# A change to a kernel

A Trainium2 kernel in raw Bass. Each change is traced through the code before it is run; then its result is given, and at the end why.

## The inputs

From the reference program:

~~~python
kernel_name = 'mk_adaln_d1_jaxref_r4_0bc225'
~~~

The reference program's inputs, by name, type and shape:

~~~text
L0_attn_x: float32 [8, 2048, 256]
L0_attn_w_qkv: float32 [256, 1536]
L0_attn_b_qkv: float32 [1536]
L0_attn_w_fc: float32 [512, 256]
L0_attn_b_fc: float32 [256]
L0_attn_gamma: float32 [256]
L0_attn_beta: float32 [256]
L0_ffn_W_r: float32 [256, 256]
L0_ffn_W_k: float32 [256, 256]
L0_ffn_W_v: float32 [256, 256]
L0_ffn_mu_r: float32 [256]
L0_ffn_mu_k: float32 [256]
L0_c: float32 [8, 256]
L0_wmod: float32 [256, 1536]
~~~

## The kernel

This version passes the check below. Parts that the changes do not touch are left out, as marked.

~~~python
from contextlib import ExitStack
import concourse.bass as bass
from concourse import mybir
F32 = mybir.dt.float32
F32R = mybir.dt.float32r
ALU = mybir.AluOpType
ACT = mybir.ActivationFunctionType
AX = mybir.AxisListType.X
P = 128
def adaln_block(nc, x, w_qkv, b_qkv, w_fc, b_fc, gamma, beta, w_r, w_k, w_v, mu_r, mu_k, c, wmod, out):
    B, L, D = x.shape
    HD = w_fc.shape[0]
    DX = 64
    H = HD // DX
    KD = D // P
    NP = H // 2
    CT = 512
    CH = L // CT
    NT = CT // P
    LAST = D - 1
    QK = 2 * HD
    SM_SCALE = float(DX) ** -0.5
    EPS_LN, EPS_ATT = 1e-5, 1e-6
# ... lines 24 to 26 left out
    with ExitStack() as ctx:
        def sb(name, shape):
            return ctx.enter_context(nc.sbuf_tensor(name, shape, F32))
        def part(name, shape):
            return ctx.enter_context(nc.sbuf_tensor(name, shape, F32R))
        def bank(name):
            return ctx.enter_context(nc.psum_tensor(name, [P, 512], F32))
        def sem(name):
            return ctx.enter_context(nc.semaphore(name))
# ... lines 36 to 60 left out
        scratch = nc.dram_tensor("row_scratch", [B, 5 * D + QK], F32)
        rows = sb("rows", [P, 4, D])
# ... lines 63 to 90 left out
        x2 = sb("x2", [P, CH, NT, D])
# ... lines 92 to 106 left out
        NR = 5 * D + QK
        CB, CA, QB, GB = 0, D, 2 * D, 2 * D + QK
# ... lines 109 to 141 left out
        row8_stored = sem("row8_stored")
        gates_loaded = sem("gates_loaded")
        ca_loaded = sem("ca_loaded")
        edge_loaded = sem("edge_loaded")
        now_ready = sem("now_ready")
        now_step = sem("now_step")
        prep_step = sem("prep_step")
# ... lines 149 to 175 left out
        att_done = sem("att_done")
# ... lines 177 to 180 left out
        x2_ready = sem("x2_ready")
# ... lines 182 to 195 left out
        k_done = sem("k_done")
# ... lines 197 to 203 left out
        ro_ready = sem("ro_ready")
        y_ready = sem("y_ready")
        y_stored = [sem(f"y_stored{s}") for s in range(2)]
        def wait_past(eng, semaphore, count):
            if not isinstance(count, int) or count > 0:
                eng.wait_ge(semaphore, count)
        block = ctx.enter_context(nc.Block())
        @block.sync
        def _(sp):
            def load_x(b, j):
                sp.dma_start(x_in[:, j], x_v[b, j]).then_inc(x_loaded[j], 16)
            def load_ca(b):
                src = scratch[b, CA:CA + D].partition_broadcast(P)
                sp.dma_start(rows[:, 3], src).then_inc(ca_loaded, 16)
                sp.dma_start(wqk_aug[P - 1:P, KD - 1, :], scratch[b, QB:QB + QK].unsqueeze(0)).then_inc(edge_loaded, 16)
                sp.dma_start(res[P - 1:P, KD - 1, :], scratch[b, CB:CB + D].unsqueeze(0)).then_inc(edge_loaded, 16)
            def load_gates(b):
                src = scratch[b, GB:GB + 3 * D].partition_broadcast(P)
                sp.dma_start(rows[:, 0:3].rearrange("p r d -> p (r d)"), src).then_inc(gates_loaded, 16)
            def next_x(b, j):
                sp.wait_ge(z_ready, CH * (b - 1) + j + 1)
                sp.wait_ge(xb_ready, CH * (b - 1) + j + 1)
                load_x(b, j)
            def next_ca(b):
                sp.wait_ge(m_ready, b)
                sp.wait_ge(wv_ready, b)
                load_ca(b)
            def next_gates(b):
                sp.wait_ge(xb_ready, CH * b)
                sp.wait_ge(now_ready, b)
                load_gates(b)
            def store_y(b, j):
                sp.wait_ge(y_ready, CH * b + j + 1)
                sp.dma_start(out_v[b, j], y[:, j % 2]).then_inc(y_stored[j % 2], 16)
            def row_steps(b):
                next_ca(b + 1)
                next_gates(b + 1)
                next_x(b + 2, 0)
                next_x(b + 2, 1)
                next_x(b + 2, 2)
                store_y(b, 0)
                next_x(b + 2, 3)
                for j in range(1, CH):
                    store_y(b, j)
            wmod_v = wmod.rearrange("(k p) n -> p k n", p=P)
            sp.dma_start(c_sb, c).then_inc(c_loaded, 16)
            load_x(0, 0)
            sp.dma_start(wmod_sb[:, :, 0:2 * D], wmod_v[:, :, 0:2 * D]).then_inc(wmod_a_loaded, 16)
            load_x(0, 1)
            load_x(0, 2)
            sp.dma_start(wmod_sb[:, :, 2 * D:6 * D], wmod_v[:, :, 2 * D:6 * D]).then_inc(wmod_b_loaded, 16)
            load_x(0, 3)
            for n, w in enumerate((w_r, w_k, w_v)):
                sp.dma_start(w_ffn[:, n], w.rearrange("(k p) n -> p k n", p=P)).then_inc(ffn_loaded, 16)
            sp.wait_ge(row8_a_ready, 1)
            sp.dma_start(scratch[:, 0:GB], row8[:, 0:GB]).then_inc(row8_stored, 16)
            sp.wait_ge(row8_stored, 16)
            load_ca(0)
            sp.wait_ge(row8_b_ready, 1)
            sp.dma_start(scratch[:, GB:NR], row8[:, GB:NR]).then_inc(row8_stored, 16)
            sp.wait_ge(row8_stored, 32)
            load_gates(0)
            for j in range(CH):
                next_x(1, j)
            row_steps(0)
            with sp.Fori(1, B - 2) as b:
                row_steps(b)
            next_ca(B - 1)
            next_gates(B - 1)
            for b in (B - 2, B - 1):
                for j in range(CH):
                    store_y(b, j)
            for s in range(2):
                sp.wait_ge(y_stored[s], 16 * B * CH // 2)
        @block.gpsimd
        def _(pool):
# ... lines 280 to 313 left out
            def rstd_a(b, j):
                layernorm_factors(CH * b + j, st_a[:, j], ag_a[:, j], st_a_done, ag_a_step, rs_a_ready, EPS_LN)
            def rstd_2(b, j):
                i, ag = CH * b + j, ag_2[:, j % 2]
                layernorm_factors(i, st_2[:, j % 2], ag, st_2_done, ag_2_step, rs_2_step, EPS_LN)
                nc.gpsimd.tensor_tensor(ag[:, 0], ag[:, 3], minus_one[:], ALU.mult).then_inc(rs_2_step, 1)
                pool.wait_ge(rs_2_step, 2 * i + 2)
                nc.gpsimd.tensor_tensor(ag[:, 1], ag[:, 0], ag[:, 7], ALU.mult).then_inc(rs_2_ready, 1)
            def rstd_o(b, j):
                i, s = CH * b + j, j % 2
                pool.wait_ge(ssq_ready, i + 1)
                nc.gpsimd.tensor_tensor(ve_o[:, s], ssq[:, s], eps_att[:], ALU.add).then_inc(ve_o_done, 1)
                pool.wait_ge(ve_o_done, i + 1)
                nc.gpsimd.tensor_tensor(rs_o[:, s], ve_o[:, s], neg_half[:], ALU.pow).then_inc(rs_o_ready, 1)
            def make_xb(b, j, first=False):
                pool.wait_ge(x_loaded[j], 16 * (b + 1))
                pool.wait_ge(gates_loaded, 16 * (b + 1))
                if not first:
                    pool.wait_ge(x2_ready, CH * (b - 1) + j + 1)
                nc.gpsimd.tensor_tensor(xb[:, j], x_in[:, j], rows[:, 1].unsqueeze(1).to_broadcast([P, NT, D]),
                                        ALU.add).then_inc(xb_ready, 1)
            def prep_wv(b):
                pool.wait_ge(ca_loaded, 16 * (b + 1))
                wait_past(pool, m_ready, b)
                nc.gpsimd.tensor_tensor(wv_aug[:], wv_t[:], rows[:, 3].unsqueeze(1).to_broadcast([P, NP, D]),
                                        ALU.mult).then_inc(wv_step, 1)
                pool.wait_ge(wv_step, 2 * b + 1)
                nc.gpsimd.tensor_tensor(wv_aug[:, :, 0:LAST], wv_aug[:, :, 0:LAST],
                                        wv_aug[:, :, LAST:D].to_broadcast([P, NP, LAST]), ALU.subtract).then_inc(wv_step, 1)
                pool.wait_ge(wv_step, 2 * b + 2)
                nc.gpsimd.tensor_copy(wv_aug[:, :, LAST], vb_col[:, :, b]).then_inc(wv_ready, 1)
            def low_xk(b, j):
                i = CH * b + j
                pool.wait_ge(xk_hi_ready, i + 1)
                nc.gpsimd.tensor_tensor(xk_lo[:], xk, xk_hi[:].bitcast(F32), ALU.subtract).then_inc(xk_lo_ready, 1)
            def add_y(b, j):
                i, s = CH * b + j, j % 2
                pool.wait_ge(ro_ready, 2 * i + 2)
                nc.gpsimd.tensor_tensor(y[:, s], y[:, s], x2[:, j], ALU.add).then_inc(y_ready, 1)
            def row_steps(b, near, far):
                n = b + 1
                rstd_o(b, 0)
                rstd_2(b, 0)
                rstd_o(b, 1)
                if near:
                    make_xb(n, 0)
                rstd_2(b, 1)
                rstd_o(b, 2)
                low_xk(b, 0)
                if near:
                    make_xb(n, 1)
                rstd_2(b, 2)
                if near:
                    make_xb(n, 2)
                rstd_o(b, 3)
                low_xk(b, 1)
                add_y(b, 0)
                rstd_2(b, 3)
                if near:
                    make_xb(n, 3)
                if far:
                    rstd_a(n + 1, 0)
                    rstd_a(n + 1, 1)
                low_xk(b, 2)
                if near:
                    prep_wv(n)
                add_y(b, 1)
                if far:
                    rstd_a(n + 1, 2)
                    rstd_a(n + 1, 3)
                low_xk(b, 3)
                add_y(b, 2)
                add_y(b, 3)
            build_constants()
            for j in range(CH):
                rstd_a(0, j)
# ... lines 390 to 393 left out
                make_xb(0, j, first=True)
            for j in range(CH):
                rstd_a(1, j)
            row_steps(0, True, True)
            with pool.Fori(1, B - 2) as b:
                row_steps(b, True, True)
            row_steps(B - 2, True, False)
            row_steps(B - 1, False, False)
        @block.scalar
        def _(act):
            def load_weights():
                act.dma_start(wqkv_sb[:], w_qkv.rearrange("(k p) n -> p k n", p=P)).then_inc(wqkv_loaded, 16)
                act.dma_start(bqk8, b_qkv[0:QK].partition_broadcast(B)).then_inc(bias_loaded, 16)
                act.dma_start(bfc8, b_fc.partition_broadcast(B)).then_inc(bias_loaded, 16)
            def load_more():
                with nc.allow_non_contiguous_dma(reason="three short vectors onto partitions"):
                    act.dma_start(bv_col[:], b_qkv[QK:3 * HD].rearrange("(n p) -> p n", p=P)).then_inc(small_loaded, 16)
                    act.dma_start(mu_col[:, 0], mu_r.rearrange("(k p) -> p k", p=P)).then_inc(small_loaded, 16)
                    act.dma_start(mu_col[:, 1], mu_k.rearrange("(k p) -> p k", p=P)).then_inc(small_loaded, 16)
                act.dma_start(wqk_last[:], w_qkv[LAST, 0:QK].partition_broadcast(P)).then_inc(small_loaded, 16)
                act.dma_start(gamma8, gamma.partition_broadcast(B)).then_inc(small_loaded, 16)
                act.dma_start(beta8, beta.partition_broadcast(B)).then_inc(small_loaded, 16)
                act.dma_start(wfc_c[:], w_fc.rearrange("(n p) d -> p n d", p=P)).then_inc(wfc_loaded, 16)
            def tanh_c():
                act.wait_ge(c_turned, 1)
                nc.scalar.activation(th_c[:], work[0][:, 0:KD * B], ACT.Tanh, scale=0.5).then_inc(c_tanh, 1)
            def copy_weights(first, dsts):
                for n, (dst, src) in enumerate(dsts):
                    act.wait_ge(w_turned, first + n + 1)
                    nc.scalar.activation(dst.rearrange("p a d -> p (a d)"), src[:], ACT.Copy).then_inc(w_copied, 1)
            def copy_z_t(b, j):
                i = CH * b + j
                for h in range(KD):
                    act.wait_ge(z_turned, 2 * i + h + 1)
                    nc.scalar.activation(z_t[:, j, h], tr[h][:], ACT.Copy).then_inc(z_t_ready, 1)
            def copy_gram(b):
                act.wait_ge(z_used, CH * (b + 1))
                nc.scalar.activation(g_sb[:, 0], gram[:, 0:D], ACT.Copy)
                nc.scalar.activation(g_sb[:, 1, P:D], gram[:, D:D + P], ACT.Copy).then_inc(g_up_ready, 1)
            def copy_gram_low(b):
                act.wait_ge(gram_turned, b + 1)
                nc.scalar.activation(g_sb[:, 1, 0:P], gram[:, D + P:2 * D], ACT.Copy).then_inc(g_ready, 1)
            def copy_gq(b):
                for m in range(KD):
                    act.wait_ge(gq_done, 2 * b + m + 1)
                    nc.scalar.activation(gq[:, m], att[m][:], ACT.Copy).then_inc(gq_ready, 1)
            def exps(b):
                act.wait_ge(s_dif_ready, b + 1)
                nc.scalar.activation(s_exp[:], s_dif[:], ACT.Exp, scale=SM_SCALE).then_inc(exp_done, 1)
            def copy_pv(b):
                for g in range(2):
                    act.wait_ge(pv_done, 2 * b + g + 1)
                    nc.scalar.activation(pv_t[:, 2 * g:2 * g + 2].rearrange("p n d -> p (n d)"), att[g][:],
                                         ACT.Copy).then_inc(pv_ready, 1)
            def squares(b, j):
                i, s = CH * b + j, j % 2
                for t in range(NT):
                    if t % 2 == 0:
                        act.wait_ge(att_done, 2 * i + t // 2 + 1)
                    sq = nc.scalar.activation(x2[:, j, t], att[t // 2][:, (t % 2) * D:(t % 2 + 1) * D], ACT.Square,
                                              scale=float(D) ** -0.5, accum_out=ssq[:, s, t:t + 1])
                sq.then_inc(ssq_ready, 1)
            def copy_h2(b, j):
                i = CH * b + j
                for h in range(KD):
                    act.wait_ge(z2_turned, 2 * i + h + 1)
                    nc.scalar.activation(h2t[:, h, 1 + j * CT:1 + (j + 1) * CT], tr[h][:], ACT.Identity,
                                         bias=mod_now[:, h:h + 1], scale=mod_now[:, 2 + h:3 + h]).then_inc(h2_ready, 1)
            def split_x(b, j):
                i = CH * b + j
                act.wait_ge(xr_mixed, i + 1)
                nc.scalar.activation(xr_hi[:], xr[:], ACT.Copy).then_inc(xr_hi_ready, 1)
                act.wait_ge(xk_mixed, i + 1)
                nc.scalar.activation(xk_hi[:], xk, ACT.Copy).then_inc(xk_hi_ready, 1)
            def take_r(b, j):
                i, s = CH * b + j, j % 2
                wait_past(act, y_stored[s], 16 * (2 * b + j // 2))
                for q in range(2):
                    act.wait_ge(r_done, 2 * i + q + 1)
                    nc.scalar.activation(y[:, s, 2 * q:2 * q + 2].rearrange("p t d -> p (t d)"), work[2 - 2 * q][:],
                                         ACT.Tanh, scale=0.5).then_inc(th_ready, 1)
            def take_k(b, j):
                i = CH * b + j
                for h in range(KD):
                    act.wait_ge(k_done, 2 * i + h + 1)
                    nc.scalar.activation(work[1 + h][:], work[1 + h][:], ACT.Relu).then_inc(k_pos_ready, 1)
                    act.wait_ge(k_pos_ready, 2 * i + h + 1)
                    nc.scalar.activation(work[1 + h][:], work[1 + h][:], ACT.Square).then_inc(k_sq_ready, 1)
                    act.wait_ge(k_sq_ready, 2 * i + h + 1)
                    nc.scalar.activation(k_hi[:, h], work[1 + h][:], ACT.Copy).then_inc(k_hi_ready, 1)
            def prep_base_qk(b):
# ... lines 485 to 489 left out
                ins.then_inc(prep_base, 1)
            def make_z2(b, j):
                i, s = CH * b + j, j % 2
                act.wait_ge(rs_2_ready, i + 1)
                for t in range(NT):
                    ins = nc.scalar.activation(z2[:, t], x2[:, j, t], ACT.Identity, bias=ag_2[:, s, 1, t:t + 1],
                                               scale=ag_2[:, s, 7, t:t + 1])
                ins.then_inc(z2_ready, 1)
            def row_steps(b, near):
                n = b + 1
                squares(b, 0)
                if near:
                    copy_z_t(n, 0)
                    prep_base_qk(n)
                squares(b, 1)
                if near:
                    copy_z_t(n, 1)
                make_z2(b, 0)
                copy_h2(b, 0)
                squares(b, 2)
                if near:
                    copy_z_t(n, 2)
                split_x(b, 0)
                make_z2(b, 1)
                take_r(b, 0)
                take_k(b, 0)
                copy_h2(b, 1)
                squares(b, 3)
                split_x(b, 1)
                if near:
                    copy_z_t(n, 3)
                    copy_gram(n)
                make_z2(b, 2)
                take_r(b, 1)
                if near:
                    copy_gram_low(n)
                take_k(b, 1)
                copy_h2(b, 2)
                if near:
                    copy_gq(n)
                split_x(b, 2)
                make_z2(b, 3)
                take_r(b, 2)
                take_k(b, 2)
                copy_h2(b, 3)
                if near:
                    exps(n)
                    copy_pv(n)
                split_x(b, 3)
                take_r(b, 3)
                take_k(b, 3)
            load_weights()
            tanh_c()
            load_more()
# ... lines 544 to 552 left out
            exps(0)
            copy_weights(2, [(w_rk_hi[:, 0], work[0]), (w_rk_hi[:, 1], work[1]), (w_v_t[:], work[2])])
            copy_pv(0)
            row_steps(0, True)
            with act.Fori(1, B - 1) as b:
                row_steps(b, True)
            row_steps(B - 1, False)
        @block.vector
        def _(dve):
            def make_silu():
                dve.wait_ge(c_tanh, 1)
                nc.vector.scalar_tensor_tensor(silu_u[:], th_c[:], 1.0, work[0][:, 0:KD * B], ALU.add,
                                               ALU.mult).then_inc(row8_step, 1)
                dve.wait_ge(row8_step, 1)
                nc.vector.tensor_scalar(silu[:], silu_u[:], 0.5, None, ALU.mult).then_inc(silu_ready, 1)
# ... lines 568 to 621 left out
            def stats_a(b, j):
                i = CH * b + j
                dve.wait_ge(x_loaded[j], 16 * (b + 1))
                for t in range(NT):
                    ins = nc.vector.bn_stats(st_a[:, j, t], x_in[:, j, t])
                ins.then_inc(st_a_done, 1)
            def make_z(b, j, first=False):
                i = CH * b + j
                dve.wait_ge(rs_a_ready, i + 1)
                if not (first and j < 2):
                    dve.wait_ge(z_used, i - 1)
                for t in range(NT):
                    ins = nc.vector.tensor_scalar(z[:, j % 2, t, 0:LAST], x_in[:, j, t, 0:LAST], ag_a[:, j, 3, t:t + 1],
                                                  ag_a[:, j, 7, t:t + 1], ALU.subtract, ALU.mult)
                ins.then_inc(z_ready, 1)
            def make_x2(b, j):
                i, s = CH * b + j, j % 2
                wait_past(dve, xk_mixed, CH * b + max(j - 1, 0))
                dve.wait_ge(rs_o_ready, i + 1)
                for t in range(NT):
                    ins = nc.vector.scalar_tensor_tensor(t_buf[:, t], att[t // 2][:, (t % 2) * D:(t % 2 + 1) * D],
                                                         rs_o[:, s, t:t + 1], g_row[:], ALU.mult, ALU.mult)
                ins.then_inc(t_done, 1)
                dve.wait_ge(t_done, i + 1)
                dve.wait_ge(xb_ready, i + 1)
                nc.vector.tensor_tensor(x2[:, j], t_buf[:], xb[:, j], ALU.add).then_inc(x2_ready, 1)
            def stats_2(b, j):
                i, s = CH * b + j, j % 2
                dve.wait_ge(x2_ready, i + 1)
                for t in range(NT):
                    ins = nc.vector.bn_stats(st_2[:, s, t], x2[:, j, t])
                ins.then_inc(st_2_done, 1)
            def mix(b, j):
                i = CH * b + j
                dve.wait_ge(x2_ready, CH * b + min(j + 2, CH))
                dve.wait_ge(h2_ready, 2 * i + 2)
                prev = h2t[:, :, j * CT:(j + 1) * CT]
                nc.vector.tensor_tensor(dif, h2t[:, :, 1 + j * CT:1 + (j + 1) * CT], prev, ALU.subtract).then_inc(dif_done, 1)
                dve.wait_ge(dif_done, i + 1)
                for n, (dst, ready) in enumerate(((xr, xr_mixed), (xk, xk_mixed))):
                    for h in range(KD):
                        ins = nc.vector.scalar_tensor_tensor(dst[:, h], dif[:, h], mu_col[:, n, h:h + 1], prev[:, h],
                                                             ALU.mult, ALU.add)
                    ins.then_inc(ready, 1)
            def low_xr(b, j):
                i = CH * b + j
                dve.wait_ge(xr_hi_ready, i + 1)
                nc.vector.tensor_tensor(xr_lo[:], xr[:], xr_hi[:].bitcast(F32), ALU.subtract).then_inc(xr_lo_ready, 1)
            def low_k(b, j):
                i = CH * b + j
                for h in range(KD):
                    dve.wait_ge(k_hi_ready, 2 * i + h + 1)
                    nc.vector.tensor_tensor(k_lo[:, h], work[1 + h][:], k_hi[:, h].bitcast(F32), ALU.subtract).then_inc(k_lo_ready, 1)
            def gate_o(b, j):
                i, s = CH * b + j, j % 2
                dve.wait_ge(th_ready, 2 * i + 2)
                for q in range(2):
                    dve.wait_ge(o_done, 2 * i + q + 1)
                    half = y[:, s, 2 * q:2 * q + 2].rearrange("p t d -> p (t d)")
                    nc.vector.scalar_tensor_tensor(half, half, 1.0, work[q][:], ALU.add, ALU.mult).then_inc(ro_ready, 1)
            def take_g(b):
                dve.wait_ge(gates_loaded, 16 * (b + 1))
                nc.vector.tensor_copy(g_row[:], rows[:, 0])
                nc.vector.tensor_copy(mod_now[:], mod_col[:, 4:8, b]).then_inc(now_step, 1)
                dve.wait_ge(now_step, 3 * b + 1)
            def take_wvf(b):
                wait_past(dve, x2_ready, CH * b + 1)
                nc.vector.tensor_tensor(wvf, w_v_t[:], rows[:, 2].unsqueeze(1).to_broadcast([P, KD, D]),
                                        ALU.mult).then_inc(now_step, 1)
                dve.wait_ge(now_step, 3 * b + 2)
                nc.vector.tensor_copy(wvf_hi[:], wvf).then_inc(now_step, 1)
                dve.wait_ge(now_step, 3 * b + 3)
                nc.vector.tensor_tensor(wvf_lo[:], wvf, wvf_hi[:].bitcast(F32), ALU.subtract).then_inc(now_ready, 1)
                dve.wait_ge(now_ready, b + 1)
            def prep_now(b):
                dve.wait_ge(ca_loaded, 16 * (b + 1))
                nc.vector.tensor_scalar(neg_d[:], rows[:, 3, LAST:D], -1.0, None, ALU.mult).then_inc(prep_step, 1)
                nc.vector.tensor_copy(d_now[:], mod_col[:, 2:4, b]).then_inc(prep_step, 1)
            def prep_qk(b):
                dve.wait_ge(prep_base, b + 1)
                for k in range(KD):
                    n = P if k < KD - 1 else P - 1
                    nc.vector.scalar_tensor_tensor(wqk_aug[0:n, k], wqkv_sb[0:n, k, 0:QK], d_now[0:n, k:k + 1],
                                                   wqk_aug[0:n, k], ALU.mult, ALU.add)
                    ins = nc.vector.scalar_tensor_tensor(res[0:n, k], last_c[0:n], neg_d[0:n], res[0:n, k],
                                                         ALU.mult, ALU.add)
                ins.then_inc(qk_ready, 1)
# ... lines 709 to 714 left out
            def softmax_dif(b):
                dve.wait_ge(score_done, b + 1)
                for g in range(2):
                    lo = g * DX
                    block = gram[lo:lo + DX, :].rearrange("p (n e) -> p n e", n=NP)[:, :, lo:lo + DX]
                    nc.vector.tensor_reduce(s_max[lo:lo + DX], block, AX, ALU.max).then_inc(sm_step, 1)
                dve.wait_ge(sm_step, 4 * b + 2)
                for g in range(2):
                    lo = g * DX
                    block = gram[lo:lo + DX, :].rearrange("p (n e) -> p n e", n=NP)[:, :, lo:lo + DX]
                    ins = nc.vector.tensor_tensor(s_dif[lo:lo + DX], block,
                                                  s_max[lo:lo + DX].unsqueeze(2).to_broadcast([DX, NP, DX]), ALU.subtract)
                ins.then_inc(s_dif_ready, 1)
            def softmax_norm(b):
                dve.wait_ge(exp_done, b + 1)
                nc.vector.tensor_reduce(s_sum[:], s_exp[:], AX, ALU.add).then_inc(sm_step, 1)
                dve.wait_ge(sm_step, 4 * b + 3)
                nc.vector.reciprocal(s_inv[:], s_sum[:]).then_inc(sm_step, 1)
                dve.wait_ge(sm_step, 4 * b + 4)
                for g in range(2):
                    lo = g * DX
                    ins = nc.vector.tensor_tensor(attn[lo:lo + DX, :, lo:lo + DX], s_exp[lo:lo + DX],
                                                  s_inv[lo:lo + DX].unsqueeze(2).to_broadcast([DX, NP, DX]), ALU.mult)
                ins.then_inc(attn_ready, 1)
            def make_m(b):
                dve.wait_ge(m_done, b + 1)
                dve.wait_ge(edge_loaded, 32 * (b + 1))
                nc.vector.tensor_tensor(m_sb[:].rearrange("p k d -> p (k d)"), gram[:],
                                        res[:].rearrange("p k d -> p (k d)"), ALU.add).then_inc(m_ready, 1)
            def row_steps(b, near, far):
                n = b + 1
                take_g(b)
                if near:
                    prep_now(n)
                make_x2(b, 0)
                stats_2(b, 0)
                take_wvf(b)
                if near:
                    make_z(n, 2)
                    prep_qk(n)
                make_x2(b, 1)
                mix(b, 0)
                stats_2(b, 1)
                low_xr(b, 0)
                make_x2(b, 2)
                stats_2(b, 2)
                low_k(b, 0)
                if near:
                    make_z(n, 3)
                mix(b, 1)
                low_xr(b, 1)
                make_x2(b, 3)
                gate_o(b, 0)
                stats_2(b, 3)
                low_k(b, 1)
                mix(b, 2)
                if far:
                    stats_a(n + 1, 0)
                low_xr(b, 2)
                if far:
                    stats_a(n + 1, 1)
                gate_o(b, 1)
                if far:
                    make_z(n + 1, 0)
                    make_z(n + 1, 1)
                low_k(b, 2)
                if near:
                    softmax_dif(n)
                    softmax_norm(n)
                mix(b, 3)
                if far:
                    stats_a(n + 1, 2)
                low_xr(b, 3)
                gate_o(b, 2)
                if far:
                    stats_a(n + 1, 3)
                if near:
                    make_m(n)
                low_k(b, 3)
                gate_o(b, 3)
            make_silu()
            stats_a(0, 0)
            take_mod_col(0, mod_a_done)
# ... lines 798 to 822 left out
            make_m(0)
            dve.wait_ge(mod_col_ready, 2)
            dve.wait_ge(w_copied, 5)
            row_steps(0, True, True)
            with dve.Fori(1, B - 2) as b:
                row_steps(b, True, True)
            row_steps(B - 2, True, False)
            row_steps(B - 1, False, False)
        @block.tensor
        def _(pe):
            mm = nc.tensor.matmul
# ... lines 834 to 838 left out
            def turn_c():
                pe.wait_ge(ident_ready, 1)
                pe.wait_ge(c_loaded, 16)
                for k in range(KD):
                    ins = nc.tensor.transpose(work[0][:, k * B:(k + 1) * B], c_sb[:, k * P:(k + 1) * P], ident[0:B, 0:B])
                ins.then_inc(c_turned, 1)
# ... lines 845 to 897 left out
            def turn_and_gram(b, j, first=False):
                i = CH * b + j
                pe.wait_ge(z_ready, i + 1)
                if first or j == 1:
                    wait_past(pe, z_t_ready, 2 * i)
                elif j == 0:
                    wait_past(pe, h2_ready, 2 * CH * (b - 1))
                else:
                    pe.wait_ge(h2_ready, 2 * (CH * (b - 1) + j - 1))
                for h in range(KD):
                    for t in range(NT):
                        ins = nc.tensor.transpose(tr[h][:, t * P:(t + 1) * P], z[:, j % 2, t, h * P:(h + 1) * P], ident[:])
                    ins.then_inc(z_turned, 1)
                if j == 0 and not first:
                    pe.wait_ge(m_ready, b)
                for t in range(NT):
                    for k in range(KD):
                        ins = mm(gram[:, k * D:(k + 1) * D - k * P], z[:, j % 2, t, k * P:(k + 1) * P], z[:, j % 2, t, k * P:D],
                                 start=(j == 0 and t == 0 and k == 0), stop=(j == CH - 1 and t == NT - 1),
                                 skip_group_check=True)
                ins.then_inc(z_used, 1)
            def attention(b, j):
                i = CH * b + j
                pe.wait_ge(m_ready, b + 1)
                pe.wait_ge(z_t_ready, 2 * i + 2)
                wait_past(pe, t_done, i)
                for q in range(2):
                    for t in (2 * q, 2 * q + 1):
                        for k in range(KD):
                            ins = mm(att[q][:, (t % 2) * D:(t % 2 + 1) * D], z_t[:, j, k, t * P:(t + 1) * P], m_sb[:, k],
                                     start=(k == 0), stop=(k == KD - 1))
                    ins.then_inc(att_done, 1)
            def turn_z2(b, j, last):
                i = CH * b + j
                pe.wait_ge(z2_ready, i + 1)
                if not last and j < CH - 1:
                    pe.wait_ge(z_t_ready, 2 * (i + 1 + CH) + 2)
                else:
                    wait_past(pe, h2_ready, 2 * i)
                for h in range(KD):
                    for t in range(NT):
                        ins = nc.tensor.transpose(tr[h][:, t * P:(t + 1) * P], z2[:, t, h * P:(h + 1) * P], ident[:])
                    ins.then_inc(z2_turned, 1)
            def ffn_r(b, j):
                i = CH * b + j
                pe.wait_ge(xr_lo_ready, i + 1)
                for q in range(2):
                    if q == 1:
                        wait_past(pe, ro_ready, 2 * i - 1)
                    for t in (2 * q, 2 * q + 1):
                        tile = slice(t * P, (t + 1) * P)
                        for ch in range(KD):
                            ins = mm3(work[2 - 2 * q][:, (t % 2) * D:(t % 2 + 1) * D],
                                      (xr_hi[:, ch, tile], xr_lo[:, ch, tile], w_rk_hi[:, 0, ch], w_rk_lo[:, 0, ch]),
                                      start=(ch == 0), stop=(ch == KD - 1))
                    ins.then_inc(r_done, 1)
            def ffn_k(b, j):
                i = CH * b + j
                pe.wait_ge(xk_lo_ready, i + 1)
                for dh in range(KD):
                    if dh == 0:
                        wait_past(pe, ro_ready, 2 * i)
                    else:
                        pe.wait_ge(th_ready, 2 * i + 1)
                    rows_dh = slice(dh * P, (dh + 1) * P)
                    for ch in range(KD):
                        ins = mm3(work[1 + dh][:],
                                  (w_rk_hi[:, 1, ch, rows_dh], w_rk_lo[:, 1, ch, rows_dh], xk_hi[:, ch], xk_lo[:, ch]),
                                  start=(ch == 0), stop=(ch == KD - 1))
                    ins.then_inc(k_done, 1)
            def ffn_out(b, j):
                i = CH * b + j
                pe.wait_ge(now_ready, b + 1)
                pe.wait_ge(k_lo_ready, 2 * i + 2)
                pe.wait_ge(th_ready, 2 * i + 2)
                for q in range(2):
                    for t in (2 * q, 2 * q + 1):
                        tile = slice(t * P, (t + 1) * P)
                        for ch in range(KD):
                            ins = mm3(work[q][:, (t % 2) * D:(t % 2 + 1) * D],
                                      (k_hi[:, ch, tile], k_lo[:, ch, tile], wvf_hi[:, ch], wvf_lo[:, ch]),
                                      start=(ch == 0), stop=(ch == KD - 1))
                    ins.then_inc(o_done, 1)
            def turn_gram(b):
                pe.wait_ge(g_up_ready, b + 1)
                nc.tensor.transpose(gram[:, D + P:2 * D], g_sb[:, 0, P:D], ident[:]).then_inc(gram_turned, 1)
# ... lines 984 to 992 left out
            def scores(b):
                pe.wait_ge(gq_ready, 2 * b + 2)
                for p in range(NP):
                    for m in range(KD):
                        ins = mm(gram[:, p * P:(p + 1) * P], gq[:, m, p * P:(p + 1) * P], wqk_aug[:, m, HD + p * P:HD + (p + 1) * P],
                                 start=(m == 0), stop=(m == KD - 1))
                ins.then_inc(score_done, 1)
            def wv_attn(b):
                pe.wait_ge(attn_ready, b + 1)
                pe.wait_ge(wv_ready, b + 1)
                for p in range(NP):
                    ins = mm(att[p // 2][:, (p % 2) * D:(p % 2 + 1) * D], attn[:, p], wv_aug[:, p], start=True, stop=True)
                    if p % 2:
                        ins.then_inc(pv_done, 1)
            def make_m(b):
                pe.wait_ge(pv_ready, 2 * b + 2)
                for k in range(KD):
                    for p in range(NP):
                        ins = mm(gram[:, k * D:(k + 1) * D], pv_t[:, p, k * P:(k + 1) * P], wfc_c[:, p], start=(p == 0), stop=(p == NP - 1))
                ins.then_inc(m_done, 1)
            def row_steps(b, first, last):
                n = b + 1
                attention(b, 0)
                if not first:
                    ffn_out(b - 1, 3)
                if not last:
                    turn_and_gram(n, 0)
                attention(b, 1)
                if not last:
                    turn_and_gram(n, 1)
                turn_z2(b, 0, last)
                attention(b, 2)
                if not last:
                    turn_and_gram(n, 2)
                ffn_r(b, 0)
                ffn_k(b, 0)
                turn_z2(b, 1, last)
                attention(b, 3)
                ffn_out(b, 0)
                if not last:
                    turn_and_gram(n, 3)
                ffn_r(b, 1)
                if not last:
                    turn_gram(n)
                ffn_k(b, 1)
                turn_z2(b, 2, last)
                if not last:
                    gram_q(n)
                ffn_out(b, 1)
                ffn_r(b, 2)
                ffn_k(b, 2)
                if not last:
                    scores(n)
                turn_z2(b, 3, last)
                ffn_out(b, 2)
                if not last:
                    wv_attn(n)
                    make_m(n)
                ffn_r(b, 3)
                ffn_k(b, 3)
                if last:
                    ffn_out(b, 3)
            turn_c()
            mod_a()
            turn_and_gram(0, 0, first=True)
# ... lines 1058 to 1074 left out
            with pe.Fori(1, B - 1) as b:
                row_steps(b, False, False)
            row_steps(B - 1, False, True)
_INS = ['L0_attn_x', 'L0_attn_w_qkv', 'L0_attn_b_qkv', 'L0_attn_w_fc', 'L0_attn_b_fc', 'L0_attn_gamma', 'L0_attn_beta',
        'L0_ffn_W_r', 'L0_ffn_W_k', 'L0_ffn_W_v', 'L0_ffn_mu_r', 'L0_ffn_mu_k', 'L0_c', 'L0_wmod']
def kernel(**inputs):
    import numpy as _np
# ... lines 1082 to 1086 left out
    for name in _INS:
        a = _np.ascontiguousarray(inputs[name])
        arrays[f"in_{name}_dram"] = a
        args.append(nc.dram_tensor(f"in_{name}_dram", a.shape, _mybir.dt.from_np(a.dtype), kind="ExternalInput").ap())
    shape = arrays["in_L0_attn_x_dram"].shape
    args.append(nc.dram_tensor("out_0_dram", shape, _mybir.dt.float32, kind="ExternalOutput").ap())
# ... lines 1093 to 1096 left out
~~~

## The check

Each version is built for the chip and then run in the instruction-level simulator with its race detector on. The run must end, and the outputs must be finite and agree with the reference within bounds. A version can fail by a data race, a semaphore race, a deadlock, NaN or inf, wrong values, a read of memory that it has not written, or a refusal by the build. The simulator fills memory that was never written with NaN and refuses most reads of bytes that still belong to an earlier tile.

## Change 1, to the kernel above

~~~diff
--- before.py
+++ after.py
@@ -142,6 +142,7 @@
         row8_stored = sem("row8_stored")
         gates_loaded = sem("gates_loaded")
         ca_loaded = sem("ca_loaded")
+        gb_loaded = sem("gb_loaded")
         edge_loaded = sem("edge_loaded")
         now_ready = sem("now_ready")
         now_step = sem("now_step")
@@ -218,8 +219,11 @@
                 sp.dma_start(wqk_aug[P - 1:P, KD - 1, :], scratch[b, QB:QB + QK].unsqueeze(0)).then_inc(edge_loaded, 16)
                 sp.dma_start(res[P - 1:P, KD - 1, :], scratch[b, CB:CB + D].unsqueeze(0)).then_inc(edge_loaded, 16)
             def load_gates(b):
-                src = scratch[b, GB:GB + 3 * D].partition_broadcast(P)
-                sp.dma_start(rows[:, 0:3].rearrange("p r d -> p (r d)"), src).then_inc(gates_loaded, 16)
+                src = scratch[b, GB:GB + 2 * D].partition_broadcast(P)
+                sp.dma_start(rows[:, 0:2].rearrange("p r d -> p (r d)"), src).then_inc(gates_loaded, 16)
+            def load_gb(b):
+                src = scratch[b, GB + 2 * D:NR].partition_broadcast(P)
+                sp.dma_start(rows[:, 2], src).then_inc(gb_loaded, 16)
             def next_x(b, j):
                 sp.wait_ge(z_ready, CH * (b - 1) + j + 1)
                 sp.wait_ge(xb_ready, CH * (b - 1) + j + 1)
@@ -230,21 +234,28 @@
                 load_ca(b)
             def next_gates(b):
                 sp.wait_ge(xb_ready, CH * b)
+                sp.wait_ge(now_step, 3 * b - 2)
+                load_gates(b)
+            def next_gb(b):
                 sp.wait_ge(now_ready, b)
-                load_gates(b)
+                load_gb(b)
             def store_y(b, j):
                 sp.wait_ge(y_ready, CH * b + j + 1)
                 sp.dma_start(out_v[b, j], y[:, j % 2]).then_inc(y_stored[j % 2], 16)
-            def row_steps(b):
-                next_ca(b + 1)
+            def row_steps(b, first):
                 next_gates(b + 1)
+                if not first:
+                    store_y(b - 1, 2)
                 next_x(b + 2, 0)
                 next_x(b + 2, 1)
+                if not first:
+                    store_y(b - 1, 3)
+                next_gb(b + 1)
                 next_x(b + 2, 2)
+                next_x(b + 2, 3)
                 store_y(b, 0)
-                next_x(b + 2, 3)
-                for j in range(1, CH):
-                    store_y(b, j)
+                store_y(b, 1)
+                next_ca(b + 2)
             wmod_v = wmod.rearrange("(k p) n -> p k n", p=P)
             sp.dma_start(c_sb, c).then_inc(c_loaded, 16)
             load_x(0, 0)
@@ -263,13 +274,17 @@
             sp.dma_start(scratch[:, GB:NR], row8[:, GB:NR]).then_inc(row8_stored, 16)
             sp.wait_ge(row8_stored, 32)
             load_gates(0)
+            load_gb(0)
             for j in range(CH):
                 next_x(1, j)
-            row_steps(0)
+            next_ca(1)
+            row_steps(0, True)
             with sp.Fori(1, B - 2) as b:
-                row_steps(b)
-            next_ca(B - 1)
+                row_steps(b, False)
             next_gates(B - 1)
+            store_y(B - 3, 2)
+            store_y(B - 3, 3)
+            next_gb(B - 1)
             for b in (B - 2, B - 1):
                 for j in range(CH):
                     store_y(b, j)
@@ -350,40 +365,43 @@
                 i, s = CH * b + j, j % 2
                 pool.wait_ge(ro_ready, 2 * i + 2)
                 nc.gpsimd.tensor_tensor(y[:, s], y[:, s], x2[:, j], ALU.add).then_inc(y_ready, 1)
-            def row_steps(b, near, far):
+            def row_steps(b, first, near, far):
                 n = b + 1
                 rstd_o(b, 0)
+                if not first:
+                    low_xk(b - 1, 3)
+                    add_y(b - 1, 2)
                 rstd_2(b, 0)
+                if near:
+                    prep_wv(n)
                 rstd_o(b, 1)
                 if near:
                     make_xb(n, 0)
                 rstd_2(b, 1)
+                if near:
+                    make_xb(n, 1)
                 rstd_o(b, 2)
                 low_xk(b, 0)
-                if near:
-                    make_xb(n, 1)
+                if not first:
+                    add_y(b - 1, 3)
                 rstd_2(b, 2)
                 if near:
                     make_xb(n, 2)
                 rstd_o(b, 3)
                 low_xk(b, 1)
+                rstd_2(b, 3)
+                if near:
+                    make_xb(n, 3)
                 add_y(b, 0)
-                rstd_2(b, 3)
-                if near:
-                    make_xb(n, 3)
                 if far:
                     rstd_a(n + 1, 0)
+                low_xk(b, 2)
+                if far:
                     rstd_a(n + 1, 1)
-                low_xk(b, 2)
-                if near:
-                    prep_wv(n)
                 add_y(b, 1)
                 if far:
                     rstd_a(n + 1, 2)
                     rstd_a(n + 1, 3)
-                low_xk(b, 3)
-                add_y(b, 2)
-                add_y(b, 3)
             build_constants()
             for j in range(CH):
                 rstd_a(0, j)
@@ -394,11 +412,14 @@
                 make_xb(0, j, first=True)
             for j in range(CH):
                 rstd_a(1, j)
-            row_steps(0, True, True)
+            row_steps(0, True, True, True)
             with pool.Fori(1, B - 2) as b:
-                row_steps(b, True, True)
-            row_steps(B - 2, True, False)
-            row_steps(B - 1, False, False)
+                row_steps(b, False, True, True)
+            row_steps(B - 2, False, True, False)
+            row_steps(B - 1, False, False, False)
+            low_xk(B - 1, 3)
+            add_y(B - 1, 2)
+            add_y(B - 1, 3)
         @block.scalar
         def _(act):
             def load_weights():
@@ -459,10 +480,12 @@
                     act.wait_ge(z2_turned, 2 * i + h + 1)
                     nc.scalar.activation(h2t[:, h, 1 + j * CT:1 + (j + 1) * CT], tr[h][:], ACT.Identity,
                                          bias=mod_now[:, h:h + 1], scale=mod_now[:, 2 + h:3 + h]).then_inc(h2_ready, 1)
-            def split_x(b, j):
+            def split_xr(b, j):
                 i = CH * b + j
                 act.wait_ge(xr_mixed, i + 1)
                 nc.scalar.activation(xr_hi[:], xr[:], ACT.Copy).then_inc(xr_hi_ready, 1)
+            def split_xk(b, j):
+                i = CH * b + j
                 act.wait_ge(xk_mixed, i + 1)
                 nc.scalar.activation(xk_hi[:], xk, ACT.Copy).then_inc(xk_hi_ready, 1)
             def take_r(b, j):
@@ -495,49 +518,55 @@
                     ins = nc.scalar.activation(z2[:, t], x2[:, j, t], ACT.Identity, bias=ag_2[:, s, 1, t:t + 1],
                                                scale=ag_2[:, s, 7, t:t + 1])
                 ins.then_inc(z2_ready, 1)
-            def row_steps(b, near):
+            def row_steps(b, first, near):
                 n = b + 1
                 squares(b, 0)
                 if near:
                     copy_z_t(n, 0)
                     prep_base_qk(n)
+                if not first:
+                    take_r(b - 1, 3)
+                    take_k(b - 1, 3)
+                make_z2(b, 0)
                 squares(b, 1)
                 if near:
                     copy_z_t(n, 1)
-                make_z2(b, 0)
                 copy_h2(b, 0)
+                split_xr(b, 0)
                 squares(b, 2)
                 if near:
                     copy_z_t(n, 2)
-                split_x(b, 0)
+                split_xk(b, 0)
                 make_z2(b, 1)
                 take_r(b, 0)
                 take_k(b, 0)
                 copy_h2(b, 1)
                 squares(b, 3)
-                split_x(b, 1)
+                make_z2(b, 2)
+                split_xr(b, 1)
                 if near:
                     copy_z_t(n, 3)
                     copy_gram(n)
-                make_z2(b, 2)
+                split_xk(b, 1)
+                if near:
+                    copy_gram_low(n)
+                copy_h2(b, 2)
                 take_r(b, 1)
-                if near:
-                    copy_gram_low(n)
+                make_z2(b, 3)
                 take_k(b, 1)
-                copy_h2(b, 2)
                 if near:
                     copy_gq(n)
-                split_x(b, 2)
-                make_z2(b, 3)
+                split_xr(b, 2)
+                split_xk(b, 2)
+                copy_h2(b, 3)
+                if near:
+                    exps(n)
                 take_r(b, 2)
+                if near:
+                    copy_pv(n)
                 take_k(b, 2)
-                copy_h2(b, 3)
-                if near:
-                    exps(n)
-                    copy_pv(n)
-                split_x(b, 3)
-                take_r(b, 3)
-                take_k(b, 3)
+                split_xr(b, 3)
+                split_xk(b, 3)
             load_weights()
             tanh_c()
             load_more()
@@ -553,10 +582,12 @@
             exps(0)
             copy_weights(2, [(w_rk_hi[:, 0], work[0]), (w_rk_hi[:, 1], work[1]), (w_v_t[:], work[2])])
             copy_pv(0)
-            row_steps(0, True)
+            row_steps(0, True, True)
             with act.Fori(1, B - 1) as b:
-                row_steps(b, True)
-            row_steps(B - 1, False)
+                row_steps(b, False, True)
+            row_steps(B - 1, False, False)
+            take_r(B - 1, 3)
+            take_k(B - 1, 3)
         @block.vector
         def _(dve):
             def make_silu():
@@ -653,6 +684,7 @@
                 ins.then_inc(st_2_done, 1)
             def mix(b, j):
                 i = CH * b + j
+                wait_past(dve, k_done, 2 * i)
                 dve.wait_ge(x2_ready, CH * b + min(j + 2, CH))
                 dve.wait_ge(h2_ready, 2 * i + 2)
                 prev = h2t[:, :, j * CT:(j + 1) * CT]
@@ -685,7 +717,8 @@
                 nc.vector.tensor_copy(mod_now[:], mod_col[:, 4:8, b]).then_inc(now_step, 1)
                 dve.wait_ge(now_step, 3 * b + 1)
             def take_wvf(b):
-                wait_past(dve, x2_ready, CH * b + 1)
+                dve.wait_ge(x2_ready, CH * b + 3)
+                dve.wait_ge(gb_loaded, 16 * (b + 1))
                 nc.vector.tensor_tensor(wvf, w_v_t[:], rows[:, 2].unsqueeze(1).to_broadcast([P, KD, D]),
                                         ALU.mult).then_inc(now_step, 1)
                 dve.wait_ge(now_step, 3 * b + 2)
@@ -741,57 +774,58 @@
                 dve.wait_ge(edge_loaded, 32 * (b + 1))
                 nc.vector.tensor_tensor(m_sb[:].rearrange("p k d -> p (k d)"), gram[:],
                                         res[:].rearrange("p k d -> p (k d)"), ALU.add).then_inc(m_ready, 1)
-            def row_steps(b, near, far):
+            def row_steps(b, first, near, far):
                 n = b + 1
                 take_g(b)
                 if near:
                     prep_now(n)
                 make_x2(b, 0)
                 stats_2(b, 0)
-                take_wvf(b)
+                if near:
+                    prep_qk(n)
+                if not first:
+                    low_k(b - 1, 3)
                 if near:
                     make_z(n, 2)
-                    prep_qk(n)
                 make_x2(b, 1)
+                stats_2(b, 1)
+                if near:
+                    make_z(n, 3)
                 mix(b, 0)
-                stats_2(b, 1)
                 low_xr(b, 0)
+                if not first:
+                    gate_o(b - 1, 3)
                 make_x2(b, 2)
                 stats_2(b, 2)
+                take_wvf(b)
                 low_k(b, 0)
-                if near:
-                    make_z(n, 3)
                 mix(b, 1)
+                make_x2(b, 3)
                 low_xr(b, 1)
-                make_x2(b, 3)
+                stats_2(b, 3)
                 gate_o(b, 0)
-                stats_2(b, 3)
-                low_k(b, 1)
-                mix(b, 2)
                 if far:
                     stats_a(n + 1, 0)
+                    stats_a(n + 1, 1)
+                mix(b, 2)
+                low_k(b, 1)
                 low_xr(b, 2)
-                if far:
-                    stats_a(n + 1, 1)
+                if near:
+                    softmax_dif(n)
                 gate_o(b, 1)
+                if near:
+                    softmax_norm(n)
                 if far:
                     make_z(n + 1, 0)
                     make_z(n + 1, 1)
+                    stats_a(n + 1, 2)
+                    stats_a(n + 1, 3)
                 low_k(b, 2)
                 if near:
-                    softmax_dif(n)
-                    softmax_norm(n)
+                    make_m(n)
                 mix(b, 3)
-                if far:
-                    stats_a(n + 1, 2)
+                gate_o(b, 2)
                 low_xr(b, 3)
-                gate_o(b, 2)
-                if far:
-                    stats_a(n + 1, 3)
-                if near:
-                    make_m(n)
-                low_k(b, 3)
-                gate_o(b, 3)
             make_silu()
             stats_a(0, 0)
             take_mod_col(0, mod_a_done)
@@ -823,11 +857,13 @@
             make_m(0)
             dve.wait_ge(mod_col_ready, 2)
             dve.wait_ge(w_copied, 5)
-            row_steps(0, True, True)
+            row_steps(0, True, True, True)
             with dve.Fori(1, B - 2) as b:
-                row_steps(b, True, True)
-            row_steps(B - 2, True, False)
-            row_steps(B - 1, False, False)
+                row_steps(b, False, True, True)
+            row_steps(B - 2, False, True, False)
+            row_steps(B - 1, False, False, False)
+            low_k(B - 1, 3)
+            gate_o(B - 1, 3)
         @block.tensor
         def _(pe):
             mm = nc.tensor.matmul
@@ -1013,11 +1049,14 @@
             def row_steps(b, first, last):
                 n = b + 1
                 attention(b, 0)
+                if not last:
+                    turn_and_gram(n, 0)
+                if not first:
+                    ffn_r(b - 1, 3)
+                    ffn_k(b - 1, 3)
+                attention(b, 1)
                 if not first:
                     ffn_out(b - 1, 3)
-                if not last:
-                    turn_and_gram(n, 0)
-                attention(b, 1)
                 if not last:
                     turn_and_gram(n, 1)
                 turn_z2(b, 0, last)
@@ -1031,27 +1070,24 @@
                 ffn_out(b, 0)
                 if not last:
                     turn_and_gram(n, 3)
-                ffn_r(b, 1)
+                turn_z2(b, 2, last)
                 if not last:
                     turn_gram(n)
+                ffn_r(b, 1)
                 ffn_k(b, 1)
-                turn_z2(b, 2, last)
                 if not last:
                     gram_q(n)
+                turn_z2(b, 3, last)
+                if not last:
+                    scores(n)
                 ffn_out(b, 1)
                 ffn_r(b, 2)
+                if not last:
+                    wv_attn(n)
                 ffn_k(b, 2)
                 if not last:
-                    scores(n)
-                turn_z2(b, 3, last)
+                    make_m(n)
                 ffn_out(b, 2)
-                if not last:
-                    wv_attn(n)
-                    make_m(n)
-                ffn_r(b, 3)
-                ffn_k(b, 3)
-                if last:
-                    ffn_out(b, 3)
             turn_c()
             mod_a()
             turn_and_gram(0, 0, first=True)
@@ -1075,6 +1111,9 @@
             with pe.Fori(1, B - 1) as b:
                 row_steps(b, False, False)
             row_steps(B - 1, False, True)
+            ffn_r(B - 1, 3)
+            ffn_k(B - 1, 3)
+            ffn_out(B - 1, 3)
 _INS = ['L0_attn_x', 'L0_attn_w_qkv', 'L0_attn_b_qkv', 'L0_attn_w_fc', 'L0_attn_b_fc', 'L0_attn_gamma', 'L0_attn_beta',
         'L0_ffn_W_r', 'L0_ffn_W_k', 'L0_ffn_W_v', 'L0_ffn_mu_r', 'L0_ffn_mu_k', 'L0_c', 'L0_wmod']
 def kernel(**inputs):
~~~

### Trace

1. Hunks in order.
 - Semaphore `gb_loaded` is added. `load_gates` now fills `rows[:, 0:2]`, and `load_gb` fills `rows[:, 2]`.
 - SP: `next_gates` waits on `now_step`, `next_gb` on `now_ready`. Stores of chunks 2 and 3 move into the next row, and `next_ca(b + 2)` moves to the row's end.
 - Pool: `low_xk(b-1,3)`, `add_y(b-1,2)` and `add_y(b-1,3)` move into row b. `prep_wv`, `make_xb` and `rstd_a` shift.
 - ACT: `split_x` becomes two helpers. `take_r/take_k(b-1,3)` move into row b. `make_z2` moves earlier.
 - DVE: `mix` gains `k_done`. `take_wvf` moves later and waits for `x2_ready` and `gb_loaded`. `low_k/gate_o(b-1,3)` move into row b.
 - PE: `ffn_r/ffn_k(b-1,3)` move into row b. `turn_z2`, `scores`, `wv_attn` and `make_m` shift.
 - Tail calls are added on five engines.

2. Do the split row loads cover the same bytes? `NR - GB` is 3D, split as 2D plus D. Row 0 is read by `take_g`, row 1 by `make_xb`, row 2 by `take_wvf`. For b=1, `next_gates` waits for `xb_ready >= 4` and `now_step >= 1`. `now_step` grows by 3 a row, and `take_g(0)` gives value 1. Later rows wait for 3b-2, which is `take_g(b-1)`. Row 2 waits for `now_ready >= b`. The next `gb_loaded` DMA is issued only after `take_wvf(b-1)` has passed its own wait, so the increments cannot mix. This closes.

3. Does `next_ca(b + 2)` come too early? It waits for `m_ready >= b+2` and `wv_ready >= b+2`, so `make_m(b+1)` has read `res` and `prep_wv(b+1)` has read row 3. `prep_now(b+1)` precedes that make_m on DVE. The last loop trip, B-3, issues `next_ca(B-1)`. The counts match.

4. Can the mix buffers be overwritten early? `mix(b,j)` waits for `k_done >= 2i`. `ffn_k(i-1)` needs `xk_lo_ready >= i` and follows `ffn_r(i-1)`, which needs `xr_lo_ready >= i`, so both low parts exist and the PE has read `xr_hi` and `xk_hi`. `split_xr` and `split_xk` follow the mix. For i=4 the producer is `ffn_k(0,3)` in PE row 1, which needs `take_r(0,3)` in ACT row 1 and `low_xk(0,3)` in pool row 1. None of these needs `mix(1,0)`. Safe, and no cycle.

5. Does the middle of a row deadlock? PE runs `scores`, `ffn_out(1)`, `ffn_r(2)`, `wv_attn`, `ffn_k(2)`, `make_m`. DVE runs `low_k(1)`, `low_xr(2)`, `softmax_dif`, `gate_o(1)`, `softmax_norm`. ACT runs `take_k(1)`, `copy_gq`, the splits, `copy_h2(3)`, `exps`, `take_r(2)`, `copy_pv`. Each wait is met by something earlier: `take_r(b,2)` needs `store_y(b,0)`, which SP issues in row b, and `make_z(n+1,1)` needs `rstd_a(n+1,1)`, after `low_xk(b,2)`, whose split follows `mix(b,2)`. No cycle is visible.

6. Are the PSUM banks safe? In `tr`, the order is gram 0, gram 1, z2 0, gram 2, z2 1, gram 3, z2 2, z2 3, which matches the waits in `turn_z2` and `turn_and_gram`. `ffn_out(b-1,3)` waits for `k_lo_ready` and `th_ready` before overwriting `work[0]` and `work[1]`. `ffn_r(b,0)` waits for `ro_ready >= 8b-1` before `work[0]`. `gram_q` is left out, but `ffn_k(b,1)` still precedes it, and that needs `gate_o(b,0)`, after `make_x2(b,3)`.

7. `k_hi` is rewritten by `take_k`. `ffn_out(j-1)` precedes `ffn_k(j)` on PE for every j, so `k_done` covers the old readers. For `ag_2`, `low_xk(b,0)` precedes `rstd_2(b,2)`, and its `split_xk(b,0)` follows `make_z2(b,0)`. Both hold.

8. The moved `add_y` calls read `x2[:, 2]` and `x2[:, 3]` of row b-1 while row b is under way. Who rewrites those bytes? Not only `make_x2`: `squares` has `nc.scalar.activation(x2[:, j, t], att[t // 2]...` as its output. So `squares(b,2)` must follow `add_y(b-1,2)`, and `squares(b,3)` must follow `add_y(b-1,3)`.

9. Chunk 2: the pool order is `rstd_o(b,0)`, `low_xk(b-1,3)`, `add_y(b-1,2)`, `rstd_2(b,0)`. ACT waits on `rs_2_ready` in `make_z2(b,0)` before `squares(b,2)`. Ordered.

10. Chunk 3, with b=1: the pool order is `rstd_2(1,1)`, `make_xb(2,1)`, `rstd_o(1,2)`, `low_xk(1,0)`, `add_y(0,3)`, `rstd_2(1,2)`. `squares(1,3)` waits only for `att_done >= 15` and 16. `attention(1,3)` waits for `t_done >= 7`, that is `make_x2(1,2)`, which needs `rs_o_ready >= 7`, that is `rstd_o(1,2)`. That lies before `add_y(0,3)` on pool.

11. Does another path order them? ACT's prior `take_k(1,0)` needs `ffn_k(1,0)`, which needs `xk_lo_ready >= 5`: again `low_xk(1,0)`, before the add. `ro_ready` comes from `gate_o(0,3)`, also before it. `take_r(1,0)` waits for `y_stored[0] >= 32`, the store of chunk 2, not chunk 3. `copy_h2(1,1)` leads back to `rstd_2(1,1)`. `turn_and_gram(2,2)` needs `make_z(2,2)`, which depends on older pool work.

12. What does `add_y(0,3)` release? Its `y_ready` leads to `store_y(0,3)`, then `y_stored[1]`, first awaited by ACT in `take_r(1,1)`, after `squares(1,3)`. The next pool results, `rs_2_ready` for chunk 2 and `xb_ready` for (2,2), reach ACT at `make_z2(1,2)` or later, also after `squares(1,3)`. In the other direction, `add_y(0,3)` waits only for `ro_ready >= 8`. So the read of `x2[:, 3]` on GpSimd and the write of it on ScalarE are unordered. The Trainium skill's architecture page says engines run in parallel and synchronise only through semaphores.

13. The former order put `add_y(b-1,3)` before `rstd_o(b,0)`, so every `squares(b,3)` followed it through `rs_o_ready`; the move removes that. `make_x2(b,3)` itself stays safe through `rstd_o(b,3)`, after the add.

14. Weighing: steps 2 to 7 found no hang, and the risk left there lies in unseen lines. The missing edge in steps 10 to 12 exists from row 1 on, with every line on it printed. In time the add may usually finish first, but a race detector that goes by ordering should report it. The forecast is a data race on `x2[:, 3]` between `add_y(b-1,3)` and `squares(b,3)`.

Verdict before the run: it fails with a data race (chance of passing: 7 in 100).

### Result

The version failed with a data race.

~~~text
RaceCondition: Single-core race (core 0)
WRITE(x2) without proper synchronization with prior op READ(x2) which is Pool instruction #235, but this WRITE is only synchronized with Pool instructions through #234.
Prior Instruction I-738 :  PL TensorTensor wait:S[ro_ready]>=R[Pool_tmp_735] out=[dt.float32@y_set+1024:[[2048, 128], [1, 1024]]] in=[dt.float32@y_set+1024:[[2048, 128], [1, 1024]], dt.float32@x2_set+3072:[[4096, 128], [1, 1024]]] op=AluOpType.add  update:S[y_ready]++1
Current Instruction I-1560 : ACT Activation wait:S[att_done]>=R[Activation_tmp_1557] out=[dt.float32@x2_set+3072:[[4096, 128], [1, 256]], dt.float32@ssq_set+4:[[8, 128], [1, 1]]] in=[dt.float32@att0_set:[[512, 128], [1, 256]], 0, 0.0625, 0] func=ActivationFunctionType.Square 
~~~

## Trying a fix

Steps 10 to 12 found this fault: Pool #235, `I-738`, is `add_y(b-1,3)` reading `x2_set+3072`; `I-1560` is the first activation of `squares(b,3)` writing there, ordered only through Pool #234. ScalarE must wait for `y_ready` to count that add before writing.

~~~diff
--- before.py
+++ after.py
@@ -468,4 +468,5 @@
                                          ACT.Copy).then_inc(pv_ready, 1)
             def squares(b, j):
+                wait_past(act, y_ready, CH * (b - 1) + j + 1)
                 i, s = CH * b + j, j % 2
                 for t in range(NT):
~~~

The count 4(b-1)+j+1 includes `add_y(b-1,j)`, so every square follows the read it overwrites; row 0 skips the wait. For chunk 3, the add needs `gate_o(b-1,3)` and `low_xk(b,0)`, whose ScalarE inputs precede `squares(b,3)`, so no cycle appears. Only Pool raises `y_ready`, in order. The other chunks already have this order. The remaining risk is another race hidden by this one, perhaps through an aliased buffer in left-out lines. Chance of passing: 77 in 100.

The patched version passed the check.

The pass confirms that the `y_ready` wait orders the add before the square; the patched version was not run on a chip. It cures the fault. The waits for chunks 0 to 2 repeat order that other waits already give. Given up is the overlap of `squares(b, 3)` with a late `add_y(b - 1, 3)`. The moves of change 1 all stay.

## Why change 1 failed

The rule is in the Trainium skill's architecture page: engines run in parallel, and unsynchronised access to one memory is a hazard. In the passing kernel the add preceded `rstd_o(b, 0)` on Pool, so `rs_o_ready` covered it for every square of chunk 3.

On a chip a late add could pick up squares in place of x2 and store wrong y for row b-1 (not run).

The trace in hindsight. The forecast was right, by the reported cause. Steps 10 to 12 decided it, and their counts hold when recounted. Step 9's order for chunk 2 also holds by the code. Step 5 held that each wait is met and that no cycle is visible; the pass of the patched version, with its added wait, settles that for the simulator. Step 6's `gram_q` remark rested on left-out lines.

To carry over. When a read of a reused buffer is moved later across a row boundary, list every writer of those bytes, including an activation whose elementwise output is only a dump beside `accum_out`. Then trace each writer's waits to the last instruction they cover on the reader's engine.
